# A change to a kernel

A Trainium2 kernel in raw Bass. Each change is traced through the code before it is run; then its result is given, and at the end why.

## The inputs

The reference program's inputs, by name, type and shape:

~~~text
x: float32 [8, 512, 256]
ctx_1024: float32 [8, 512, 256]
mask_BxS2_ff0: float32 [8, 512]
mask_Bx1xS_if1: int32 [8, 1, 512]
g_xattn: float32 [2]
g_ffn: float32 [2]
L0_xattn_Wq: float32 [256, 256]
L0_xattn_bq: float32 [256]
L0_xattn_Wk: float32 [256, 256]
L0_xattn_bk: float32 [256]
L0_xattn_Wv: float32 [256, 256]
L0_xattn_bv: float32 [256]
L0_xattn_Wp: float32 [256, 256]
L0_xattn_bp: float32 [256]
L0_ffn_gate_weight: float32 [32, 256]
L0_ffn_gate_up_proj: float32 [32, 384, 256]
L0_ffn_down_proj: float32 [32, 256, 192]
L1_xattn_Wq: float32 [256, 256]
L1_xattn_bq: float32 [256]
L1_xattn_Wk: float32 [256, 256]
L1_xattn_bk: float32 [256]
L1_xattn_Wv: float32 [256, 256]
L1_xattn_bv: float32 [256]
L1_xattn_Wo: float32 [256, 256]
L1_xattn_bo: float32 [256]
L1_ffn_wg: float32 [256, 8]
L1_ffn_w1: float32 [8, 256, 1024]
L1_ffn_b1: float32 [8, 1024]
L1_ffn_w2: float32 [8, 1024, 256]
L1_ffn_b2: float32 [8, 256]
~~~

## The kernel

This version passes the check below. Parts that the changes do not touch are left out, as marked.

~~~python
from contextlib import ExitStack
import concourse.bass as bass
from concourse import mybir
from concourse.alu_op_type import AluOpType as ALU
F32 = mybir.dt.float32
BF16 = mybir.dt.bfloat16
U32 = mybir.dt.uint32
I32 = mybir.dt.int32
ACT = mybir.ActivationFunctionType
AX = mybir.AxisListType
P = 128
B, S, D = 8, 512, 256
T = B * S
HEADS, DH = 16, 16
NT = S // P
NC = D // P
GROUPS = HEADS // 4
PAIRS = GROUPS // 2
EPS = 1e-5
SCALE = DH ** -0.5
HIDDEN = -float(2 ** 100)
Q_TERM = (0, 0, 1, 1, 0, 2)
K_TERM = (0, 1, 0, 1, 2, 0)
STACK = DH * len(Q_TERM)
# ... lines 25 to 58 left out
def pipeline(eng, n_items, prologue, iteration):
    prologue((0, 0))
    iteration((0, 0), (0, 1))
    with eng.Fori(1, n_items // 2) as it:
        iteration((it - 1, 1), (it, 0))
        iteration((it, 0), (it, 1))
    iteration((n_items // 2 - 1, 1), None)
def constants(c, g_xattn, g_ffn, table, rows1, x1, x3):
# ... lines 67 to 69 left out
    c.before = sb(c, ctx, "before", [P, P], BF16)
# ... lines 71 to 89 left out
    sem = lambda n: ctx.enter_context(nc.semaphore(n))
# ... lines 91 to 121 left out
def constants_gpsimd(c, pool, ii):
    pool.memset(c.ident[:, :], 0.0)
    pool.memset(c.identb[:, :], 0.0)
    pool.memset(c.before[:, :], 1.0)
    pool.memset(c.hide_st[:, :], 0.0)
    pool.memset(c.hide_max[:, :], 0.0).then_inc(c.tables, 1)
    pool.iota(ii[:, 200:200 + SPARE // P], pattern=[[P, SPARE // P]], base=T, channel_multiplier=1).then_inc(c.iota_s, 1)
    pool.iota(ii[:, 1:1 + NT], pattern=[[P, NT]], base=0, channel_multiplier=1)
    pool.iota(ii[:, 8:8 + E0], pattern=[[-CAP0, E0]], base=int(NOWHERE0), channel_multiplier=0)
    pool.iota(ii[:, 40:56].rearrange("p (k e) -> p k e", k=2), pattern=[[-SLOTS, 2], [-CAP1, E1]],
              base=int(NOWHERE1), channel_multiplier=0)
    pool.iota(ii[:, 256:256 + P], pattern=[[1, P]], base=0, channel_multiplier=0)
    pool.iota(ii[:, 512:512 + NT * (SLOTS // P)].rearrange("p (t h) -> p t h", t=NT), pattern=[[P, NT], [0, SLOTS // P]],
              base=0, channel_multiplier=0)
    pool.iota(ii[:, 384:385], pattern=[[1, 1]], base=1, channel_multiplier=1)
    pool.iota(ii[:, 400:400 + SLOTS // P].rearrange("p (e s) -> p e s", e=E0), pattern=[[0, E0], [P, CAP0 // P]],
              base=T + 1, channel_multiplier=1)
    pool.iota(ii[:, 56:64], pattern=[[1, E1]], base=0, channel_multiplier=0)
    n = CAP1 // P
    pool.iota(ii[:, 64:64 + E1 * n].rearrange("p (e s) -> p e s", e=E1),
              pattern=[[0, E1], [P, n]], base=0, channel_multiplier=1)
    pool.iota(ii[:, 128:128 + E1 * n].rearrange("p (e s) -> p e s", e=E1),
              pattern=[[CAP1, E1], [P, n]], base=0, channel_multiplier=1).then_inc(c.iota_s, 1)
    pool.wait_ge(c.tables, 1)
    for m in (c.ident, c.identb):
        pool.affine_select(out=m[:, :], in_=m[:, :], compare_op=ALU.not_equal, fill=1.0,
                           base=0, pattern=[[-1, P]], channel_multiplier=1)
    pool.affine_select(out=c.before[:, :], in_=c.before[:, :], compare_op=ALU.is_gt, fill=0.0,
                       base=0, pattern=[[1, P]], channel_multiplier=-1)
    pool.affine_select(out=c.hide_st[:, :], in_=c.hide_st[:, :], compare_op=ALU.is_ge, fill=HIDDEN,
                       base=0, pattern=[[1, P]], channel_multiplier=-1)
    pool.affine_select(out=c.hide_max[:, :], in_=c.hide_max[:, :], compare_op=ALU.is_ge, fill=HIDDEN,
                       base=S - P, pattern=[[-1, S]], channel_multiplier=1).then_inc(c.tables, 1)
    pool.wait_ge(c.tables, 2)
    pool.wait_ge(c.half_set, 1)
N_BANK = 2
N_MX, N_ST = 2, 3
TRIPS = {
    0: ("c", 2, 0, 0, 0), 1: ("c", 2, 1, 0, 1),
    3: ("k", 2, 0, 0, 0), 4: ("k", 2, 0, 1, 0), 17: ("shift", 0, 1, 0, 1),
        8: ("o", -1, 3, 0, 1), 9: ("k", 2, 1, 0, 0), 11: ("n", -1, 0, 0, 1), 12: ("k", 2, 1, 1, 0), 13: ("n", -1, 1, 0, 0),
    15: ("p", -1, 0, 0, 0), 16: ("p", -1, 0, 1, 0), 19: ("p", -1, 1, 0, 1), 21: ("p", -1, 1, 1, 1),
    24: ("x", 3, 0, 0, 1), 27: ("o", 0, 0, 0, 1), 31: ("x", 3, 1, 0, 0), 32: ("v", 2, 0, 0, 1), 35: ("v", 2, 0, 1, 1),
    49: ("shift", 1, 0, 0, 0), 39: ("o", 0, 1, 0, 0), 40: ("y", -1, 0, 0, 1), 41: ("y", -1, 1, 0, 0),
    43: ("v", 2, 1, 0, 1), 45: ("lg", -1, 0, 0, 0), 47: ("v", 2, 1, 1, 1), 51: ("q", 3, 0, 0, 1), 52: ("rank", -1, 0, 0, 0),
    53: ("q", 3, 0, 1, 1), 55: ("o", 0, 2, 0, 0), 56: ("q", 3, 1, 0, 1), 60: ("q", 3, 1, 1, 1)}
PER_ITEM = {"x": 2, "q": 2, "c": 2, "k": 2, "v": 2, "o": 4, "n": 2, "p": 2, "y": 2, "lg": 1, "rank": 1, "shift": 2, "list": 1}
TWO_PARTS = ("q", "k", "v", "p")
# ... lines 170 to 175 stand in the diff
ONE_HOT_AT = {6: (30, 30, 31, 31, 32, 32, 33, 33, 34, 34, 35, 35, 36, 36, 37, 37),
              7: (1, 1, 2, 2, 3, 3, 4, 4, 5, 5, 6, 6, 7, 7, 8, 8)}
LIST_AT = {6: (32, 34, 36, 38), 7: (2, 4, 6, 8)}
ENLIST_AT = {6: 38, 7: 9}
def whole_banks():
    return {u: ((u // NT, u % NT, 0),) for u in range(STEPS)}
def shared_banks():
    banks = {}
    for h in range(0, HEADS, 2):
        u = NT * h
        banks[u] = ((h, 0, 0), (h, 2, P))
        banks[u + 2] = ((h, 3, 0),)
        banks[u + 3] = ((h, 1, 0), (h + 1, 1, 2 * P))
        banks[u + 5] = ((h + 1, 0, 0), (h + 1, 2, P))
        banks[u + 7] = ((h + 1, 3, 0),)
    return banks
def score_banks(packed):
    banks = {}
    for g in range(GROUPS):
        if not packed:
            banks.update({16 * g + u: ((4 * g + u % 4, u // 4, 0),) for u in range(16)})
            continue
        for j, u in enumerate((0, 2, 3, 5)):
            banks[16 * g + u] = ((4 * g + j, 0, 0),)
        for j, u in enumerate((7, 8, 10, 11)):
            banks[16 * g + u] = ((4 * g + j, 3, 0), (4 * g + j, 1, P))
        for j, u in enumerate((13, 15)):
            banks[16 * g + u] = ((4 * g + 2 * j, 2, 0), (4 * g + 2 * j + 1, 2, 2 * P))
    return banks
class Layer:
    def __init__(self, c, ctx, layer):
        t_ = lambda name, shape, dt=F32: sb(c, ctx, f"{name}_{layer}", shape, dt)
        sem = lambda n: ctx.enter_context(c.nc.semaphore(f"{n}_{layer}"))
        self.wq, self.wk, self.wv, self.wp = (t_(n, [P, NC, D]) for n in ("wq", "wk", "wv", "wp"))
        self.bq, self.bk, self.bv = (t_(n, [P, NC]) for n in ("bq", "bk", "bv"))
        self.bp3, self.bq3 = t_("bp3", [P, D], BF16), t_("bq3", [P, D], BF16)
        self.wr = t_("wr", [P, NC, (E0, E1)[layer]])
        self.qst = [t_(f"qst{i}", [P, HEADS, S], BF16) for i in range(2)]
        self.kst = [t_(f"kst{i}", [P, HEADS, S], BF16) for i in range(2)]
        self.va = [t_(f"va{i}", [P, NT, HEADS, 32]) for i in range(3)]
        self.m3T = [t_(f"m3T{i}", [3 * HEADS // 2, S], BF16) for i in range(2)]
        if layer:
            self.mask3 = t_("mask3", [P, B * S], BF16)
            self.maskc = t_("maskc", [P, B * NT])
            self.gidx = t_("gidx", [P, E1, CAP1 // P], U32)
            self.gfl, self.late = t_("gfl", [P, E1, CAP1 // P]), t_("late", [P, E1, CAP1 // P])
            flat_ = lambda tile: tile[:, :, :].rearrange("p h s -> p (h s)").bitcast(F32)
            self.w1 = flat_(self.qst[0])[:, 0:NC * F1].rearrange("p (c f) -> p c f", c=NC)
            self.h = [flat_(tile[1]).rearrange("p (k s) -> p k s", k=F1 // P) for tile in (self.qst, self.kst)]
            self.w2 = flat_(self.qst[0])[:, NC * F1:2 * NC * F1].rearrange("p (c d) -> p c d", d=D)
# ... lines 226 to 246 left out
def attention(c, layer, a, x_in, ctx_in, mask, wq, bq, wk, bk, wv, bv, wp, bp, wroute, x_out, rows,
              qk_dram, mask_dram, tot0=None, token=None, slots=None, ffn=None):
# ... lines 249 to 262 left out
    MAX_BANKS = shared_banks() if causal else whole_banks()
    N_MAX = len(MAX_BANKS)
    MAX_NO = {u: i for i, u in enumerate(sorted(MAX_BANKS))}
# ... lines 266 to 268 left out
    SCORE_NO = {u: i for i, u in enumerate(sorted(SCORE_BANKS))}
# ... lines 270 to 273 left out
    with ExitStack() as ctx:
# ... lines 275 to 279 left out
        qst, kst, va, m3T = a.qst, a.kst, a.va, a.m3T
# ... lines 281 to 300 left out
        N_ROW = 2 if layer else 1
# ... lines 302 to 316 left out
            hv = [t_(f"hv{i}", [P, 8, N_HI], BF16) for i in range(2)]
            listed, part_ = t_("listed", [P, NT, N_HI]), t_("part_", [P, NT, N_HI])
            found, missing = t_("found", [P, N_HI]), t_("missing", [P, N_HI])
            stored = t_("stored", [P, N_HI])
            number = [t_(f"number{i}", [P, NT]) for i in range(2)]
            place = [t_(f"place{i}", [P, NT, 8], U32) for i in range(2)]
        if layer:
            mask3, maskc = a.mask3, a.maskc
        bank_ = lambda n: ctx.enter_context(nc.psum_tensor(f"{n}_{layer}", [P, 512], F32))
        work = [bank_(f"work{i}") for i in range(N_BANK)]
        mxb = [bank_(f"mxb{i}") for i in range(N_MX)]
        stb = [bank_(f"stb{i}") for i in range(N_ST)]
        ob = bank_("ob")
        if layer == 0:
            route_nat, bv3 = pt[0:E0, 0, 0:D], pt[:, 0, D:D + 3 * NC].rearrange("p (c r) -> p c r", c=NC)
            mrow = pt[0:B, 1, :]
            mparts = pt[0:B, 2:4, :].rearrange("p n s -> p (n s)").bitcast(BF16)[:, 0:3 * S].rearrange("p (r s) -> p r s", r=3)
            b_f = pt[0:3, 4, 0:D]
            b_h = [oT[0][0:3, :].bitcast(BF16)[:, r * D:(r + 1) * D] for r in range(3)]
            empty = pt[:, 5:10, :].rearrange("p n s -> p (n s)")[:, 0:SPARE // P * W1].rearrange("p (t w) -> p t w", w=W1)
            ii = on[:, :, :].rearrange("p t d -> p (t d)").bitcast(I32)
        names = ("x_in", "c_in", "res_in", "parts_out", "x_out", "scat0", "scat1", "shift_in0", "shift_in1",
                 "max_full", "max_free", "st_full", "st_free", "pt_free", "ob_evac",
                 "nchain", "stat_rdy", "pchain", "rstd_rdy", "xn_rdy", "hi_q", "hi_k", "rest_q", "rest_k", "mid_q", "mid_k",
                 "lo_q", "lo_k", "mchain0", "mchain1", "ochain", "nchain2", "stat2_rdy", "pchain2", "rstd2_rdy", "row_rdy",
                 "rchain", "lg_rdy", "ex_rdy", "sel_rdy", "idx_rdy", "mrdy", "gate_rdy", "row_out",
                 "hchain", "lo_rdy", "lchain", "blank_rdy", "blank_out", "place_rdy", "stored_in", "k_out", "ffn_in", "ichain")
        s = {n: sem(n) for n in names}
        full = {kind: sem(f"{kind}_full") for kind in PER_ITEM}
        evac = {kind: sem(f"{kind}_evac") for kind in PER_ITEM}
        stack_in = [[sem(f"stack_in{i}_{g}") for g in range(GROUPS)] for i in range(2)]
        N_STACK = 16 * (13 if causal else 12)
        block = ctx.enter_context(nc.Block(no_gpsimd_drain=True))
        ITERATIONS = range(-2, B + 2)
        FRONT = ("x", "q", "c", "k", "v")
        def item(it, k):
            return it + k if 0 <= it + k < B else None
        def bank_of(kind, t, b=None):
            if b == 0 and kind == "k":
                return stb[1 + t]
            if b == 0 and kind in ("q", "v"):
                return work[t]
            return work[BANK[kind, t]]
        EARLY = sum(u < 32 for u in MAX_BANKS)
        def max_bank(n, u):
            i = MAX_NO[u]
            if n == 0 and i < EARLY:
# ... lines 364 to 372 stand in the diff
            return kt * P if causal else 0
        def k_to(qt):
            return (qt + 1) * P if causal else S
        def quad(b, u):
            return (STEPS * b + u) // 4
        def slot(b, u):
            if PACKED:
                return SCORE_NO[u] % (N_SCORE // GROUPS)
            return quad(b, u) % (PT_SLOTS // 4) * 4 + u % 4
        def weights_of(b, g, kt, j):
            if not PACKED:
                return pt[:, slot(b, 16 * g + 4 * kt + j), q_from(kt):S]
            at, first = {0: (0, j), 1: (P, 4 + j), 2: (2 * P * (j % 2), 8 + j // 2), 3: (0, 4 + j)}[kt]
            return pt[:, first, at:at + S - q_from(kt)]
        @block.sync
        def _(sp):
            def load_x(n):
                wait(sp, s["xn_rdy"], n)
                sp.dma_start(xin[:, :, :], x_in[rows_of(n), :].rearrange("(t p) d -> p t d", p=P)).then_inc(s["x_in"], 16)
            def load_ctx(n):
                wait(sp, full["c"], 2 * n)
                sp.dma_start(crow[:, :, :], ctx_in[rows_of(n), :].rearrange("(t p) d -> p t d", p=P)).then_inc(s["c_in"], 16)
            def load_residual(b):
                wait(sp, s["x_out"], 16 * b)
                wait(sp, s["row_rdy"], b)
                sp.dma_start(xres[:, :, :], x_in[rows_of(b), :].rearrange("(t p) d -> p t d", p=P)).then_inc(s["res_in"], 16)
            def first_store():
                for side, ready, stored in ((1, s["lo_k"], s["k_out"]), (0, s["lo_q"], s["parts_out"])):
                    sp.wait_ge(ready, 1)
                    sp.dma_start(qk_dram[0][side].rearrange("r (c p) s -> p (r c) s", p=P),
                                 parts[:, side, :, :, :].rearrange("p r c s -> p (r c) s")).then_inc(stored, 16)
            def parts_store(n):
                sp.wait_ge(s["lo_q"], n + 1)
                sp.wait_ge(s["lo_k"], n + 1)
                for g in range(GROUPS):
                    wait(sp, stack_in[n % 2][g], N_STACK * (n // 2))
                sp.dma_start(qk_dram[n % 2].rearrange("i r (c p) s -> p (i r c) s", p=P),
                             parts[:, :, :, :, :].rearrange("p i r c s -> p (i r c) s")).then_inc(s["parts_out"], 16)
            def stack(n, g):
                par = n % 2
# ... lines 413 to 418 stand in the diff
                        sp.dma_start(dst[par][DH * r:DH * r + DH, 4 * g:4 * g + 4, :],
                                     qk_dram[par][side, term].rearrange("(h d) s -> d h s", d=DH)[:, 4 * g:4 * g + 4, :]).then_inc(stack_in[par][g], 16)
                if causal:
                    sp.dma_start(kst[par][ROW_MASK:ROW_MASK + 3, 4 * g:4 * g + 4, :],
                                 mask_dram[:, n:n + 1, :].to_broadcast([3, 4, S])).then_inc(stack_in[par][g], 16)
            def shift(n, hf):
                sp.wait_ge(evac["shift"], 2 * n + hf + 1)
                for r in range(3):
                    sp.dma_start(qst[n % 2][ROW_SHIFT + r:ROW_SHIFT + r + 1, HALF * hf:HALF * hf + HALF, :],
                                 m3T[hf][HALF * r:HALF * (r + 1), :]).then_inc(s[f"shift_in{hf}"], 16)
            def store(b):
                sp.wait_ge(evac["p"], 2 * b + 2)
                sp.dma_start(x_out[rows_of(b), :].rearrange("(t p) d -> p t d", p=P), xres[:, :, :]).then_inc(s["x_out"], 16)
            def store_rows(b):
                sp.wait_ge(s["row_rdy"], b + 1)
                sp.wait_ge(s["gate_rdy"], b + 1)
                sp.dma_start(rows[rows_of(b), :].rearrange("(t p) w -> p t w", p=P), rowb[0][:, :, :]).then_inc(s["row_out"], 16)
            load_x(0)
            load_ctx(0)
            if layer == 0:
                sp.dma_start(wk_s[:, :, :], wk.rearrange("(c p) n -> p c n", p=P)).then_inc(a.b_in, 16)
                for b_, s_ in ((bk, bk_s), (bq, bq_s)):
                    sp.dma_start(s_[:, :], b_.rearrange("(c p) -> p c", p=P), allow_slow_non_contiguous=True).then_inc(a.b_in, 16)
                for w, s_ in ((wq, wq_s), (wv, wv_s)):
                    sp.dma_start(s_[:, :, :], w.rearrange("(c p) n -> p c n", p=P)).then_inc(a.w_in, 16)
                sp.dma_start(mrow, mask).then_inc(a.l_in, 16)
                sp.dma_start(wp_s[:, :, :], wp.rearrange("(c p) n -> p c n", p=P)).then_inc(a.l_in, 16)
                sp.dma_start(bv_s[:, :], bv.rearrange("(c p) -> p c", p=P), allow_slow_non_contiguous=True).then_inc(a.l_in, 16)
                sp.dma_start(b_f, bp.partition_broadcast(3)).then_inc(a.l_in, 16)
                sp.dma_start(route_nat, wroute).then_inc(a.l_in, 16)
                sp.wait_ge(a.stack_ones, 1)
                ones = m3T[0][0:3, :].unsqueeze(1).to_broadcast([3, HEADS, S])
                sp.dma_start(kst[0][ROW_SHIFT:ROW_SHIFT + 3, :, :], ones).then_inc(a.w_ones, 16)
                sp.dma_start(qst[0][ROW_MASK:ROW_MASK + 3, :, :], ones).then_inc(a.w_ones, 16)
            load_ctx(1)
            load_x(1)
            if layer == 0:
                sp.wait_ge(a.m_rdy, 6)
                sp.dma_start(mask_dram.rearrange("r b s -> b r s"), mparts).then_inc(a.m_out, 16)
                sp.wait_ge(s["blank_rdy"], 1)
                sp.dma_start(slots.rearrange("(p h) o -> p (h o)", p=P), stored[:, :]).then_inc(s["blank_out"], 16)
            first_store()
            if layer == 0:
                sp.wait_ge(a.m_out, 16)
                sp.wait_ge(a.w_ones, 32)
            for g in range(GROUPS):
                stack(0, g)
                if g == 0:
                    load_x(2)
            if layer == 0:
                sp.dma_start(kst[1][ROW_SHIFT:ROW_SHIFT + 3, :, :], ones).then_inc(a.w_ones1, 16)
                sp.dma_start(qst[1][ROW_MASK:ROW_MASK + 3, :, :], ones).then_inc(a.w_ones1, 16)
                empty_store(c, sp, empty)
            load_residual(0)
            for it in ITERATIONS:
                prev, cur, nxt, nn, n3 = (item(it, k) for k in range(-1, 4))
# ... lines 475 to 521 left out
        def _(pe):
# ... lines 523 to 622 left out
            def maxima(n, u):
                par = n % 2
                rows_used = STACK + 3 if causal else STACK
                if u % 16 == 0:
                    pe.wait_ge(stack_in[par][u // 16], N_STACK * (n // 2 + 1))
                    if n == 0 and u == 0:
                        pe.wait_ge(a.w_ones, 32)
                        if causal:
                            pe.wait_ge(a.w_put, 1)
                    if causal and n == 1 and u == 0:
                        pe.wait_ge(a.w_ones1, 32)
                if u not in MAX_BANKS:
                    return
                bank, freed = max_bank(n, u)
                wait(pe, s["max_free"], freed)
                for h, qt, at in MAX_BANKS[u]:
                    out, nk = bank[:, at:at + k_to(qt)], k_to(qt)
                    last = pe.matmul(out, qst[par][0:rows_used, h, qt * P:(qt + 1) * P], kst[par][0:rows_used, h, 0:nk],
                                     start=True, stop=True)
                last.then_inc(s["max_full"], 1)
            def scores(b, u):
# ... lines 644 to 653 left out
                for h, kt, at in SCORE_BANKS[u]:
                    to = at if PACKED else q_from(kt)
                    last = pe.matmul(bank[:, to:to + S - q_from(kt)], kst[par][0:ROWS, h, kt * P:(kt + 1) * P],
                                     qst[par][0:ROWS, h, q_from(kt):S], start=True, stop=not causal)
                    if causal:
                        last = pe.matmul(bank[:, to:to + P], c.identb[:, :], c.hide_st[:, :], start=False, stop=True)
                last.then_inc(s["st_full"], 1)
            def values(b, g, call):
                at = sorted(VALUE_CALLS)[call]
                if g == 0 and call == 0:
                    pe.wait_ge(evac["v"], 2 * b + 2)
                scored = sum(u < 16 * (g + 1) and u // 16 == g and {kt for _, kt, _ in SCORE_BANKS[u]} <= USED[at] for u in SCORE_BANKS)
                pe.wait_ge(s["st_free"], N_SCORE * b + N_SCORE // GROUPS * g + scored)
                if call == 0:
                    wait(pe, s["ob_evac"], 4 * b + g)
                for kt in VALUE_CALLS[at]:
                    for j in range(4):
                        last = pe.matmul(ob[32 * j:32 * j + 32, q_from(kt):S], va[b % 3][:, kt, 4 * g + j, :],
                                         weights_of(b, g, kt, j), start=kt == 0, stop=kt == VALUE_CALLS[max(VALUE_CALLS)][-1],
                                         tile_position=(0, 32 * j))
                last.then_inc(s["pt_free"], 1)
            def first():
                for kind in ("c", "k", "x", "q", "v"):
                    if kind == "c":
                        keep(30 if layer == 0 else 60, mxb[0])
                    for t in range(2):
                        for part in range(2 if kind in TWO_PARTS else 1):
                            trip(kind, 0, t, part)
                keep(140, mxb[0])
            def set_up():
                pe.wait_ge(a.l_in, 80)
                for cc in range(NC):
                    last = pe.transpose(stb[0][:, cc * E0:(cc + 1) * E0], route_nat[:, cc * P:(cc + 1) * P], c.ident[0:E0, 0:E0])
                last.then_inc(a.w_t, 1)
                pe.wait_ge(a.bv_rdy, 2)
                for ci in range(NC):
                    last = pe.matmul(ob[0:3, 0:D], bv3[:, ci, :], wp_s[:, ci, :], start=ci == 0, stop=ci == NC - 1)
                last.then_inc(a.bv_out, 1)
            if layer == 0:
                pe.wait_ge(c.tables, 2)
            first()
            if layer == 0:
                set_up()
            for it in ITERATIONS:
                prev, cur, nxt = (item(it, k) for k in range(-1, 2))
                if it == 0:
                    pe.wait_ge(a.va_ones, 1)
                    if layer == 0:
                        pe.wait_ge(c.made, 1)
                        pe.wait_ge(a.b_chain, N_SPLIT + 2)
                for u in range(STEPS):
                    if cur is not None:
# ... lines 706 to 716 stand in the diff
                        if u >= at and (u - at) % 16 == 0 and cur is not None:
                            values(cur, (u - at) // 16, call)
                    if layer == 0 and LISTED <= it - 2 < B and u in LIST_AT[it - 2]:
                        list_(it - 2, LIST_AT[it - 2].index(u))
                    if u in TRIPS:
                        kind, k, t, part, _ = TRIPS[u]
                        if it >= B and item(it, k) == B - 1 and part == 0:
                            pe.wait_ge(s["max_free"], N_MAX * B)
                            keep({"n": 10, "p": 10 * (t == 0), "y": 90 * (t == 0), "lg": 10}.get(kind, 0), mxb[0])
                        if item(it, k) is not None and (kind not in FRONT or item(it, k) > 0):
                            trip(kind, item(it, k), t, part)
        @block.scalar
        def _(act):
            def exps(b, u):
                if u not in SCORE_BANKS:
                    return
                no = N_SCORE * b + SCORE_NO[u]
                if PACKED and u % 16 in (0, 7):
                    wait(act, s["pt_free"], N_CALL * b + u // 16 * 2 - (1 if u % 16 == 0 else 0))
                if not PACKED and u % 4 == 0:
                    last = quad(b, u) - PT_SLOTS // 4
                    wait(act, s["pt_free"], last // (4 // len(VALUE_CALLS)) + 1)
                act.wait_ge(s["st_full"], no + 1)
                q0 = 0 if PACKED else q_from(SCORE_BANKS[u][0][1])
                act.activation(pt[:, slot(b, u), q0:S], stb[no % N_ST][:, q0:S], ACT.Exp, scale=SCALE).then_inc(s["st_free"], 1)
            def outputs(b, g):
                act.wait_ge(s["pt_free"], N_CALL * b + len(VALUE_CALLS) * (g + 1))
                wait(act, full["o"], 4 * b + g - 1)
                act.activation(oT[g % 2][:, :], ob[:, :], ACT.Copy).then_inc(s["ob_evac"], 1)
            def evacuate(kind, b, t):
                src = bank_of(kind, t, b)
                act.wait_ge(full[kind], 2 * b + t + 1)
                if kind == "x":
                    wait(act, full["q"], 2 * b)
                    act.activation(xT[:, t, :], src[:, :], ACT.Copy).then_inc(evac["x"], 1)
                elif kind == "c":
                    wait(act, full["v"], 2 * b)
                    act.activation(cT[:, t, :], src[:, :], ACT.Copy).then_inc(evac["c"], 1)
                elif kind == "n":
                    wait(act, full["p"], 2 * b)
                    act.activation(onT[:, t, :], src[:, :], ACT.Copy).then_inc(evac["n"], 1)
                elif kind == "y":
                    wait(act, full["lg"], b)
                    act.activation(yT[:, t, :], src[:, :], ACT.Copy).then_inc(evac["y"], 1)
                elif kind == "v":
                    if t == 0 and b == 0:
                        act.wait_ge(a.va_ones, 1)
# ... lines 764 to 767 left out
                    act.activation(va[b % 3][:, 2 * t:2 * t + 2, :, 0:DH],
                                   src[:, :].rearrange("p (t h d) -> p t h d", t=2, h=HEADS), ACT.Copy).then_inc(evac["v"], 1)
                else:
                    side = 0 if kind == "q" else 1
                    if t == 0:
                        wait(act, s["parts_out"], 16 * b)
                        if b == 1:
                            act.wait_ge(s["k_out"], 16)
                    if layer and side == 0:
                        hi = act.activation(parts[:, 0, 0, t, :], src[:, :], ACT.Copy)
                        done = act.activation(qk[:, 0, t, :], src[:, :], ACT.Copy)
                    else:
                        bias = (bq_s, bk_s)[side][:, t:t + 1]
                        hi = act.activation(parts[:, side, 0, t, :], src[:, :], ACT.Identity, bias=bias)
                        done = act.activation(qk[:, side, t, :], src[:, :], ACT.Identity, bias=bias)
# ... lines 783 to 792 left out
            def norm2_apply(b, i):
                if i == 0:
                    act.wait_ge(s["rstd2_rdy"], b + 1)
                    if layer:
                        wait(act, s[f"scat{b % 2}"], 16 * NSCAT * (b // 2))
                    else:
                        wait(act, s["row_out"], 16 * b)
                last = act.activation(rowb[b % N_ROW][:, i, 0:D], xres[:, i, :], ACT.Identity, bias=shift2[:, i:i + 1],
                                      scale=rstdb[:, i:i + 1])
                if i == NT - 1:
                    last.then_inc(s["row_rdy"], 1)
            def middle(n, side):
                act.wait_ge(s[("rest_q", "rest_k")[side]], n + 1)
                wait(act, s["parts_out"], 16 * n)
                for cc in range(NC):
                    last = act.activation(parts[:, side, 1, cc, :], qk[:, side, cc, :], ACT.Copy)
                last.then_inc(s[("mid_q", "mid_k")[side]], 1)
            def shift_out(n, hf):
                act.wait_ge(full["shift"], 2 * n + hf + 1)
                wait(act, s[f"shift_in{hf}"], 48 * n)
                if layer == 0 and n == 0 and hf == 0:
                    act.wait_ge(a.w_ones, 32)
                    act.wait_ge(a.w_ones1, 32)
                act.activation(m3T[hf][:, :], bank_of("shift", hf)[0:3 * HALF, :], ACT.Copy).then_inc(evac["shift"], 1)
                if n == 0 and hf == 0:
                    act.wait_ge(evac["shift"], 1)
                    for r in range(3):
                        act.dma_start(qst[0][ROW_SHIFT + r:ROW_SHIFT + r + 1, 0:HALF, :],
                                      m3T[0][HALF * r:HALF * (r + 1), :]).then_inc(s["shift_in0"], 16)
            def route(b):
                act.wait_ge(s["lg_rdy"], b + 1)
                act.activation(ex[:, :, :], lgs[:, :, :], ACT.Exp).then_inc(s["ex_rdy"], 1)
            if layer == 0:
                constants_scalar(c, act)
            evacuate("c", 0, 0)
            evacuate("c", 0, 1)
            for i in range(NT):
                norm1_apply(0, i)
            evacuate("x", 0, 0)
            evacuate("x", 0, 1)
            if layer == 0:
                act.wait_ge(a.b_in, 48)
            evacuate("k", 0, 0)
            evacuate("k", 0, 1)
            evacuate("q", 0, 0)
            evacuate("q", 0, 1)
            middle(0, 1)
# ... lines 840 to 845 stand in the diff
                if layer == 0 and it == 0:
                    act.wait_ge(c.empty_out, 16)
                    act.wait_ge(a.m_out, 16)
                    act.wait_ge(a.b_chain, N_SPLIT + 2)
                for u in range(STEPS):
                    if cur is not None:
                        exps(cur, u)
                    if u == 3 and nn is not None:
                        middle(nn, 0)
                    if u == 21 and nn is not None:
                        middle(nn, 1)
                    if u == 18 and cur is not None:
                        shift_out(cur, 1)
                    if u == 50 and nxt is not None:
                        shift_out(nxt, 0)
                    if u in (16, 17, 18, 20) and n3 is not None:
                        norm1_apply(n3, (16, 17, 18, 20).index(u))
                    if u in (33, 34, 35, 36) and prev is not None:
                        norm2_apply(prev, u - 33)
                    if u == 3 and prev is not None:
                        outputs(prev, 3)
                    if u in (19, 35, 51) and cur is not None:
                        outputs(cur, u // 16 - 1)
                    if u == 47 and prev is not None:
                        route(prev)
                    if u in TRIPS:
                        kind, k, t, part, _ = TRIPS[u]
                        ours = kind in ("x", "c", "n", "y") or kind in ("q", "k", "v") and part == 1
                        if ours and item(it, k) is not None and (kind not in FRONT or item(it, k) > 0):
                            evacuate(kind, item(it, k), t)
        @block.vector
        def _(dve):
            def norm1_stats(n, i):
                if i == 0:
                    dve.wait_ge(s["x_in"], 16 * (n + 1))
                dve.bn_stats(st6[:, i, :], xin[:, i, :]).then_inc(s["nchain"], 1)
            def norm1_mean(n):
                dve.wait_ge(s["nchain"], (NT + 1) * n + NT)
                for i in range(NT):
                    last = dve.bn_aggr(mv[:, i, :], st6[:, i, :])
                last.then_inc(s["nchain"], 1)
                dve.wait_ge(s["nchain"], (NT + 1) * (n + 1))
                dve.tensor_scalar(minus1[:, :], mv[:, :, 0], -1.0, None, ALU.mult).then_inc(s["stat_rdy"], 1)
            def maxima(n, u):
                got, _ = max_bank(n, u)
                dve.wait_ge(s["max_full"], N_MAX * n + MAX_NO[u] + 1)
                for h, qt, at in MAX_BANKS[u]:
                    if causal:
                        last = dve.tensor_tensor_reduce(got[:, at:at + k_to(qt)], got[:, at:at + k_to(qt)], c.hide_max[:, S - k_to(qt):S],
                                                        op0=ALU.add, op1=ALU.max, scale=1.0, scalar=HIDDEN, accum_out=nmx[:, qt, h:h + 1])
                    else:
                        last = dve.tensor_reduce(nmx[:, qt, h:h + 1], got[:, at:at + k_to(qt)], AX.X, ALU.max, negate=True)
                last.then_inc(s["max_free"], 1)
# ... lines 899 to 920 left out
            def normalise(b, g):
                src = bank_of("o", g)[:, :].rearrange("p (t j c) -> p t j c", t=NT, j=4)
                dve.wait_ge(full["o"], 4 * b + g + 1)
                dve.reciprocal(rec4[:, :, :], src[:, :, :, DH]).then_inc(s["ochain"], 1)
# ... lines 925 to 927 left out
                dve.tensor_tensor(on[:, :, 4 * DH * g:4 * DH * (g + 1)].rearrange("p t (j d) -> p t j d", j=4), src[:, :, :, 0:DH],
                                  rec4[:, :, :].unsqueeze(3).to_broadcast([P, NT, 4, DH]), ALU.mult).then_inc(evac["o"], 1)
# ... lines 930 to 1071 left out
                dve.wait_ge(evac["q"], 2)
                dve.wait_ge(s["hi_q"], 1)
                for cc in range(NC):
                    last = dve.tensor_tensor(qk[:, 0, cc, :], qk[:, 0, cc, :], parts[:, 0, 0, cc, :], ALU.subtract)
                last.then_inc(s["rest_q"], 1)
                dve.wait_ge(s["mid_q"], 1)
                for cc in range(NC):
                    last = dve.tensor_tensor(parts[:, 0, 2, cc, :], qk[:, 0, cc, :], parts[:, 0, 1, cc, :], ALU.subtract)
                last.then_inc(s["lo_q"], 1)
            def set_up():
                dve.wait_ge(a.l_in, 80)
                dve.tensor_copy(bv3, bv_s[:, :].unsqueeze(2).to_broadcast([P, NC, 3])).then_inc(a.bv_rdy, 1)
                dve.tensor_scalar(wp_s[:, :, :], wp_s[:, :, :], c.gates[:, 0:1], None, ALU.mult).then_inc(a.bv_rdy, 1)
                dve.tensor_scalar(mrow, mrow, 1.0 / SCALE, None, ALU.mult).then_inc(a.m_rdy, 1)
                for r in range(3):
                    dve.wait_ge(a.m_rdy, 1 + 2 * r)
                    dve.tensor_copy(mparts[:, r, :], mrow).then_inc(a.m_rdy, 1)
                    if r < 2:
                        dve.wait_ge(a.m_rdy, 2 + 2 * r)
                        dve.tensor_tensor(mrow, mrow, mparts[:, r, :], ALU.subtract).then_inc(a.m_rdy, 1)
                dve.memset(bp3[:, :], 0.0)
                dve.memset(base[:, :, :], 0.0)
                dve.memset(stored[:, :], 0.0).then_inc(s["blank_rdy"], 1)
                dve.memset(listed[:, :, :], 0.0).then_inc(a.zeroed, 1)
            def set_up_bias():
                dve.wait_ge(a.w_t, 1)
                dve.tensor_copy(wr_s[:, :, :], stb[0][:, 0:NC * E0].rearrange("p (c e) -> p c e", c=NC)).then_inc(a.w_put, 1)
                dve.tensor_scalar(b_f, b_f, c.gates[0:3, 0:1], None, ALU.mult).then_inc(a.b_chain, 1)
                dve.wait_ge(a.bv_out, 1)
                dve.wait_ge(a.b_chain, 1)
                dve.tensor_tensor(b_f, b_f, ob[0:3, 0:D], ALU.add).then_inc(a.b_chain, 1)
                dve.wait_ge(a.zeroed, 1)
                dve.wait_ge(a.b_chain, 2)
                for link in range(N_SPLIT):
                    split_bias(c, dve, a, bp3, b_f, b_h, link, 2)
            if layer == 0:
                dve.memset(c.mhalf[:, :], -0.5).then_inc(c.half_set, 1)
                dve.memset(m3T[0][:, :], 1.0).then_inc(a.stack_ones, 1)
            else:
                dve.memset(base[:, :, :], 0.0).then_inc(a.zeroed, 1)
            for i in range(NT):
                norm1_stats(0, i)
            norm1_mean(0)
            if layer == 0:
                constants_vector(c, dve, ii, empty)
                set_up()
            split_first()
            for it in ITERATIONS:
                done, prev, cur, nxt, nn, n3 = (item(it, k) for k in range(-2, 4))
                for u in range(STEPS):
                    if layer == 0 and it == -2 and u == 14:
# ... lines 1123 to 1132 stand in the diff
                        for no, at in enumerate(ONE_HOT_AT[done]):
                            if at == u:
                                one_hot(done, no // 4, no % 4)
                        if u == ENLIST_AT[done]:
                            enlist(done)
                    if u in (13, 14) and cur is not None:
                        shift_part(cur, 1, u - 13)
                    if u == 14 and cur is not None:
                        shift_part(cur, 1, 2)
                    if u == 8 and prev is not None:
                        normalise(prev, 3)
                    if u in (9, 10, 11, 12) and n3 is not None:
                        norm1_stats(n3, u - 9)
                    if u == 13 and n3 is not None:
                        norm1_mean(n3)
                    if u in (17, 22) and prev is not None:
                        add_residual(prev, (17, 22).index(u))
                    if u in (23, 24, 26, 27) and prev is not None:
                        norm2_stats(prev, (23, 24, 26, 27).index(u))
                    if u == 28 and cur is not None:
                        normalise(cur, 0)
                    if u == 29 and prev is not None:
                        norm2_mean(prev)
                    if u in (45, 46) and nxt is not None:
                        shift_part(nxt, 0, u - 45)
                    if u == 46 and nxt is not None:
                        shift_part(nxt, 0, 2)
                    if u == 39 and cur is not None:
                        normalise(cur, 1)
                    if u in (45, 46) and prev is not None:
                        route(prev, u - 45)
                    if 48 <= u < 54 and prev is not None:
                        route(prev, u - 46)
                    if u == 53 and prev is not None:
                        route(prev, 8)
                    if u == 54 and prev is not None:
                        route(prev, 9)
                        route(prev, 10)
                    if u == 55 and cur is not None:
                        normalise(cur, 2)
                    if 56 <= u < 45 + N_LINK and prev is not None:
                        route(prev, u - 45)
            if token is not None:
                dve.wait_ge(s["lchain"], B - LISTED)
                dve.scalar_tensor_tensor(out=part_[:, :, :], in0=listed[:, :, :], scalar=0.0, in1=c.tile_no[:, :].rearrange("p (t h) -> p t h", t=NT),
                                         op0=ALU.is_gt, op1=ALU.mult).then_inc(s["lchain"], 1)
                dve.wait_ge(s["lchain"], B - LISTED + 1)
# ... lines 1180 to 1203 left out
        def _(pool):
# ... lines 1205 to 1216 left out
            def rest(n, side):
                pool.wait_ge(evac[("q", "k")[side]], 2 * n + 2)
                pool.wait_ge(s[("hi_q", "hi_k")[side]], n + 1)
                for cc in range(NC):
                    last = pool.tensor_tensor(qk[:, side, cc, :], qk[:, side, cc, :], parts[:, side, 0, cc, :], ALU.subtract)
                last.then_inc(s[("rest_q", "rest_k")[side]], 1)
            def low(n, side):
                pool.wait_ge(s[("mid_q", "mid_k")[side]], n + 1)
                for cc in range(NC):
                    last = pool.tensor_tensor(parts[:, side, 2, cc, :], qk[:, side, cc, :], parts[:, side, 1, cc, :], ALU.subtract)
                last.then_inc(s[("lo_q", "lo_k")[side]], 1)
# ... lines 1228 to 1254 left out
            for it in ITERATIONS:
                done, prev, nn, n3 = item(it, -2), item(it, -1), item(it, 2), item(it, 3)
                nn = nn or None
                for u in range(STEPS):
                    if layer == 0 and it == -2 and u == 15:
# ... lines 1260 to 1281 left out
def experts0(c, table, gate_up, down, x, token, a, mask, wq, bq, wk, bk, wv, bv, wp, bp, wroute):
# ... lines 1283 to 1286 left out
    N_ROW, AHEAD = 6, 4
    with ExitStack() as ctx:
# ... lines 1289 to 1511 left out
        def _(pool):
# ... lines 1513 to 1525 left out
            for e in range(AHEAD):
                gather(e)
            for e in range(E0):
                if e + AHEAD < E0:
                    gather(e + AHEAD)
# ... lines 1531 to 1759 left out
def program(nc, a, out):
    with ExitStack() as ctx:
        c = Chip(nc, ctx)
        dram = lambda n, shape, dt=F32: nc.dram_tensor(n, shape, dt, kind="Internal").ap()
# ... lines 1764 to 1768 left out
        qk_dram = [dram(f"qk_parts{i}", (2, 3, D, S), BF16) for i in range(2)]
# ... lines 1770 to 1774 left out
        with ExitStack() as own:
            attention(c, 0, Layer(c, own, 0), flat(a["x"]), flat(a["ctx_1024"]), a["mask_BxS2_ff0"],
                      *(a[pre + n] for n in ("Wq", "bq", "Wk", "bk", "Wv", "bv", "Wp", "bp")),
                      a["L0_ffn_gate_weight"], x1, table, qk_dram, mask_dram, token=token, slots=slots)
        pre = "L1_xattn_"
        tot0 = sb(c, ctx, "tot0", [P, E1])
        with ExitStack() as own:
# ... lines 1782 to 1788 left out
            attention(c, 1, second, x1, flat(a["ctx_1024"]), *args, x3, rows1, qk_dram, mask_dram, tot0, ffn=ffn)
# ... lines 1790 to 1804 left out
~~~

## The check

Each version is built for the chip and then run in the instruction-level simulator with its race detector on. The run must end, and the outputs must be finite and agree with the reference within bounds. A version can fail by a data race, a semaphore race, a deadlock, NaN or inf, wrong values, a read of memory that it has not written, or a refusal by the build. The simulator fills memory that was never written with NaN and refuses most reads of bytes that still belong to an earlier tile.

## Change 1, to the kernel above

~~~diff
--- before.py
+++ after.py
@@ -170,6 +170,8 @@
 BANK = {(kind, t): bank for kind, _, t, _, bank in TRIPS.values()}
 STEPS = 64
 BEHIND = 13
+AHEAD = 5
+FILLED = AHEAD + 10
 N_HI = SLOTS // P
 LISTED = 6
 SCATTER_AT = {6: (0, 4), 23: (4, 8), 30: (8, 20), 43: (20, 32)}
@@ -364,9 +366,13 @@
                 ring = (*mxb, *stb)
                 return ring[i % len(ring)], i - len(ring) + 1
             return mxb[i % N_MX], N_MAX * n + i - N_MX + 1
-        def filling(u):
-            share = STEPS - BEHIND
-            return range(share * u // STEPS, share * (u + 1) // STEPS)
+        def filling(it, u):
+            if it == -2:
+                return range(0, AHEAD) if u == 8 else range(AHEAD + (u - 24) // 4, AHEAD + (u - 23) // 4) if u >= 24 else ()
+            if it == -1:
+                share = STEPS - BEHIND - FILLED
+                return range(FILLED + share * u // STEPS, FILLED + share * (u + 1) // STEPS)
+            return ()
         def rows_of(b):
             return slice(b * S, (b + 1) * S)
         def q_from(kt):
@@ -413,6 +419,8 @@
                 sp.wait_ge(s["k_out"], 16)
                 wait(sp, s["st_full"], N_SCORE * (n - 2) + N_SCORE // GROUPS * (g + 1))
                 for side, dst, terms in ((1, kst, K_TERM), (0, qst, Q_TERM)):
+                    if side == 0 and n == 0 and g == 0:
+                        continue
                     if side == 0 or n > 0:
                         sp.wait_ge(s["parts_out"], 16 * (n + 1))
                     for r, term in enumerate(terms):
@@ -706,11 +714,10 @@
                         scores(cur, u)
                     if u < BEHIND and cur is not None:
                         maxima(cur, u + STEPS - BEHIND)
-                    if u >= BEHIND and nxt is not None and (nxt or layer):
+                    if u >= BEHIND and nxt:
                         maxima(nxt, u - BEHIND)
-                    if nxt == 0 and not layer:
-                        for first_u in filling(u):
-                            maxima(0, first_u)
+                    for first_u in filling(it, u):
+                        maxima(0, first_u)
                     for call, at in enumerate(sorted(VALUE_CALLS)):
                         if u == at - 16 and prev is not None:
                             values(prev, GROUPS - 1, call)
@@ -840,6 +847,10 @@
             middle(0, 0)
             evacuate("v", 0, 0)
             evacuate("v", 0, 1)
+            act.wait_ge(s["parts_out"], 16)
+            for r, term in enumerate(Q_TERM):
+                act.dma_start(qst[0][DH * r:DH * r + DH, 0:4, :],
+                              qk_dram[0][0, term].rearrange("(h d) s -> d h s", d=DH)[:, 0:4, :]).then_inc(stack_in[0][0], 16)
             for it in ITERATIONS:
                 prev, cur, nxt, nn, n3 = (item(it, k) for k in range(-1, 4))
                 nn = nn or None
@@ -1123,10 +1134,10 @@
                         set_up_bias()
                     if u < BEHIND and cur is not None and u + STEPS - BEHIND in MAX_BANKS:
                         maxima(cur, u + STEPS - BEHIND)
-                    if u >= BEHIND and nxt is not None and (nxt or layer) and u - BEHIND in MAX_BANKS:
+                    if u >= BEHIND and nxt and u - BEHIND in MAX_BANKS:
                         maxima(nxt, u - BEHIND)
-                    if nxt == 0 and not layer:
-                        for first_u in filling(u):
+                    if it < 0:
+                        for first_u in filling(it, u):
                             if first_u in MAX_BANKS:
                                 maxima(0, first_u)
                     if layer == 0 and done is not None and done >= LISTED:
~~~

### Trace

**Step 1. The hunks.**
- Constants: `AHEAD = 5` and `FILLED = 15` are new module names.
- `filling(it, u)`: item 0's maxima now run in iteration -2 as well as -1, in both layers. This touches `mxb`, the `stb` ring, `max_full` and `max_free`.
- SP `stack`: the q loop is skipped for n=0, g=0. This touches `qst[0]` heads 0 to 3 and `stack_in[0][0]`.
- PE loop: `maxima(nxt, ...)` only for nxt > 0, with `filling(it, u)` unconditional.
- ACT: six DMAs into `qst[0]` after a wait on `parts_out`, ahead of the iteration loop.
- DVE loop: the same schedule change as on PE, guarded by `it < 0`.

**Step 2. New names.** `experts0` assigns its own `N_ROW, AHEAD = 6, 4`, a local that shadows the module's 5, and its `range(AHEAD)` uses the local. `attention`'s `filling` reads the module value unless a left-out line rebinds it. No clash is visible.

**Step 3. Does the schedule cover every u once?** For it=-2:
- u=8 gives 0 to 4.
- u=24 gives range(5, 5), which is empty.
- u=27 gives range(5+0, 5+1), so 5.
- u=31 gives 6.
- u=63 gives range(5+9, 5+10), so 14.

For it=-1, share = 64-13-15 = 36:
- u=0 gives range(15, 15).
- u=1 gives range(15, 16).
- u=63 gives range(50, 51).

In iteration 0, `maxima(cur, u + STEPS - BEHIND)` for u=0 to 12 gives 51 to 63. The union is 0 to 63 without repeats. PE and DVE walk it in the same order, and both drop u values outside `MAX_BANKS`. The counts `N_MAX * n + MAX_NO[u] + 1` stay in step.

**Step 4. Does `stack_in[0][0]` still reach its count?** PE waits for `N_STACK * (n // 2 + 1)`, which is 16·13 = 208 when causal. SP's `stack(0, 0)` issues six k transfers and one mask transfer (112). ACT issues six q transfers (96). The sum is 208; without the mask it is 192 = 16·12. Both fit.

The wait is for the full total of item 0's transfers on that semaphore, and SP issues item 2's only behind its wait on `st_full`, so partial completions of several DMAs cannot satisfy it early. The DMA page of the Trainium skill warns that an intermediate value says nothing about which bytes have landed; here only the full total is awaited.

**Step 5. Can ACT's new wait be met?** `act.wait_ge(s["parts_out"], 16)` needs the second DMA of `first_store`, which waits for `lo_q >= 1`. `lo_q` comes from DVE's `split_first`, which needs `mid_q`, and ACT's `middle(0, 0)` comes earlier than the new wait. `split_first` stands before DVE's loop, so the chain does not depend on iteration -2. The call of GpSimd's `low` that raises `lo_k` belongs to left-out lines, as it did before. On SP, `first_store` follows waits on `m_rdy` and `blank_rdy`, both raised by DVE's `set_up`, also ahead of the loop. Closed on what is printed.

**Step 6. Operands of the ACT DMAs.** Source and destination expressions match SP's with n=0, g=0, `par` 0: BF16 to BF16, and no PSUM side. An ACT-issued plain copy is HWDGE. The `parts_out` wait orders the reads of `qk_dram[0][0]` after their store. `qst[0]` rows 0 to 95 are apart from the shift and mask rows only if `ROW_SHIFT` and `ROW_MASK` are at or above `STACK` = 96; those lines are left out.

**Step 7. What does the first maxima on PE wait for?** At it=-2, u=8, PE calls `maxima(0, 0)`:
- `pe.wait_ge(stack_in[par][u // 16], ...)`: met per Steps 4 and 5.
- `pe.wait_ge(a.w_ones, 32)`: met by SP's two ones DMAs in layer 0.
- `if causal: pe.wait_ge(a.w_put, 1)`.

Is layer 0 causal? The `a.w_ones1` wait that PE makes under `causal` is raised in SP code under `layer == 0`. `mask_dram`, which `stack` reads under `causal`, is written under `layer == 0`, and SP waits for it (`a.m_out`) before layer 0's `stack(0, g)`. Layer 1 has `mask3` instead. The assignment of `causal` is left out, but these lines agree on layer 0.

**Step 8. Who raises `a.w_put`, and when?** The printed incrementer is in DVE's `set_up_bias`: `dve.tensor_copy(wr_s..., stb[0]...).then_inc(a.w_put, 1)`. Its call stands under `if layer == 0 and it == -2 and u == 14:`. The diff leaves that guard alone and shows `set_up_bias()` only as context. No printed line raises it earlier: `set_up` before the loop raises `bv_rdy`, `m_rdy`, `blank_rdy` and `zeroed`.

**Step 9. Does DVE reach u=14?** DVE at it=-2, u=8: `if it < 0: for first_u in filling(it, u): if first_u in MAX_BANKS: maxima(0, first_u)`. `filling(-2, 8)` is 0 to 4. With `shared_banks`, u=0 is a key (h=0), so `maxima(0, 0)` runs. Its first wait is `dve.wait_ge(s["max_full"], N_MAX * 0 + 0 + 1)`, that is `max_full >= 1`.

The only printed increment of `max_full` is on PE's matmuls in `maxima`. The first of them comes after PE's wait on `a.w_put >= 1`. The wait that DVE makes at u=8 stands in its stream before `set_up_bias` at u=14. So:
- PE waits for `w_put`, which DVE would raise at u=14.
- DVE waits at u=8 for `max_full`, which PE would raise only after `w_put`.

Each engine's waits are in its own program order, so neither can go past. This is a cycle on every schedule.

**Step 10. Was it open before?** Previously layer 0's item 0 filling ran when `nxt == 0`, which is it=-1, a whole iteration after DVE's u=14 of it=-2. The cycle is therefore created by the `u == 8` branch. The wait has a purpose: with ring `(*mxb, *stb)`, bank i=2 (u=3) is `stb[0]`, where PE's `set_up` left the transposes that `set_up_bias` copies out.

**Step 11. The remaining places.** Layer 1 has no `w_put` wait if it is not causal, so its early filling is not caught by this cycle. Bank i=3 (u=5) uses `stb[1]`, which held item 0's k results. `stack_in` transitively follows the k parts, which follow ACT's evacuation of that bank; its increments are in left-out lines.

**Step 12. Weighing.** The cycle in Step 9 lies in layer 0's first iteration, ahead of any output, and holds whatever the timings. No possible race in left-out lines would precede it with certainty. The forecast is that PE stalls on `a.w_put` and DVE on `max_full`, and the run stops as a deadlock.

Verdict before the run: it deadlocks (chance of passing: 3 in 100).

### Result

The version deadlocked.

~~~text
DeadlockException: Deadlock detected!
simulate(): machine quiescent with 27 timeline(s) still parked — deadlock:
  core 0 I-1056: parked on SemWait { wait: SyncWait { sync_type: semaphore, id: 116, ant_name: Some("w_put_0"), wait_mode: sem_ge_imm, wait_value: Some(1), wait_reg: None }, receive_overhead_ns: 29 }
  core 0 I-5270: parked on SemWait { wait: SyncWait { sync_type: semaphore, id: 143, ant_name: Some("rstd_rdy_0"), wait_mode: sem_ge_imm, wait_value: Some(2), wait_reg: None }, receive_overhead_ns: 4 }
[cut]
~~~

## Trying a fix

Step 9 found this cycle: I-1056 waits for `w_put_0` at 1, PE's wait in `maxima(0, 0)`. I-5270's `rstd_rdy_0` at 2 is likely ACT, starved of item 1's statistics, DVE steps 9 to 13. Filling must start no earlier than `set_up_bias()`, at 14.

~~~diff
--- before.py
+++ after.py
@@ -369,5 +369,5 @@
         def filling(it, u):
             if it == -2:
-                return range(0, AHEAD) if u == 8 else range(AHEAD + (u - 24) // 4, AHEAD + (u - 23) // 4) if u >= 24 else ()
+                return range(0, AHEAD) if u == 14 else range(AHEAD + (u - 24) // 4, AHEAD + (u - 23) // 4) if u >= 24 else ()
             if it == -1:
                 share = STEPS - BEHIND - FILLED
~~~

At u=14 DVE calls `set_up_bias()` before the filling, so `w_put` rises before DVE waits for `max_full`; item 1's statistics precede both. The range stays 0 to 4 on both engines, so order and counts hold, and the `w_put` guard on `stb[0]` stays. The remaining risk is a race over the early use of `stb` or `qst[0]`, or a cycle in left-out lines, that the deadlock hid. A pass is likely. Chance of passing: 84 in 100.

The patched version passed the check.

The pass bears out that the order at u=8 made the cycle, and the run shows no second fault; the patched version was not run on a chip. The patch cures it: `w_put` still guards `stb[0]`. It gives up the first filling's start at u=8, now 14 in both layers. "Filling must start no earlier than `set_up_bias()`, at 14" fixes the order, not the number: the guard `it == -2 and u == 14` could move to u=8 or earlier instead. Even the order is needed only while PE waits for `w_put` at u=0 of the maxima: `stb[0]` is first used at their u=3, so the first two banks could be filled ahead of `set_up_bias()` if that wait moved there (not run). The reading of `rstd_rdy_0` rests on left-out lines.

## Why change 1 failed

The rule comes from the code: each engine passes its waits in program order, so a wait that stands ahead of the increment it depends on never ends if the partner can raise what it waits for only after that increment.

In the earlier passing kernel, item 0's filling in layer 0 began in iteration -1, after `set_up_bias` in -2.

A chip would hang too (not run): the cycle lies in the semaphore waits themselves.

The trace in hindsight. Step 9 decided it, with Step 8 supplying the position of `set_up_bias`. The printed part of the message shows PE's half of the cycle; the vector engine's wait on `max_full` is not in it and is read from the printed code.

Step 7 inferred that layer 0 is causal, the assignment being left out; PE parked on a wait that stands under `if causal:` settles that. Steps 5, 6 and 11 rested partly on left-out lines: `lo_k`, `ROW_SHIFT` and `ROW_MASK`, the increments of the k evacuation. PE reaches that wait only after its wait for 208 on `stack_in[0][0]`, which needs ACT's transfers and so `parts_out`; the message therefore shows that the chain of Step 5, `lo_k` included, did close. The deadlocked run does not test `ROW_SHIFT` on `qst[0]` or the reuse of `stb[1]`, though the patched version passed the simulator with the same ACT transfers and the same ring of banks.

To carry over. When work shared by two engines is moved earlier in their loops, list every wait inside the moved work and find the engine that raises each. In that engine's order the increment must come ahead of every wait that can be met only once the listed wait has passed, directly or through a third engine.
